# A change to a kernel

A Trainium2 kernel in raw Bass. Each change is traced through the code before it is run; then its result is given, and at the end why.

## The inputs

The reference program's inputs, by name, type and shape:

~~~text
x: float32 [4, 512, 256]
cond_1024: float32 [4, 256]
L0_cond_adaln_mamba_w: float32 [256, 768]
L0_cond_adaln_mamba_b: float32 [768]
L0_cond_adaln_mlp_w: float32 [256, 768]
L0_cond_adaln_mlp_b: float32 [768]
L0_cond_mlp_w1: float32 [256, 512]
L0_cond_mlp_w2: float32 [256, 512]
L0_cond_mlp_w3: float32 [512, 256]
L0_cond_fwd_in_w: float32 [256, 1024]
L0_cond_fwd_xproj_w: float32 [512, 640]
L0_cond_fwd_dt_bias: float32 [512]
L0_cond_fwd_A_log: float32 [512, 64]
L0_cond_fwd_D: float32 [512]
L0_cond_fwd_out_w: float32 [512, 256]
L0_cond_bwd_in_w: float32 [256, 1024]
L0_cond_bwd_xproj_w: float32 [512, 640]
L0_cond_bwd_dt_bias: float32 [512]
L0_cond_bwd_A_log: float32 [512, 64]
L0_cond_bwd_D: float32 [512]
L0_cond_bwd_out_w: float32 [512, 256]
L1_cond_mat_qkv_w: float32 [768, 256]
L1_cond_q_bias: float32 [256]
L1_cond_v_bias: float32 [256]
L1_cond_scale_mul: float32 [1, 16, 1, 1]
L1_cond_proj_w: float32 [256, 256]
L1_cond_proj_b: float32 [256]
L1_cond_ada_w: float32 [1536, 256]
L1_cond_ada_b: float32 [1536]
L1_cond_fc1_w: float32 [1024, 256]
L1_cond_fc1_b: float32 [1024]
L1_cond_fc2_w: float32 [256, 1024]
L1_cond_fc2_b: float32 [256]
~~~

## The kernel

This version passes the check below. Parts that the changes do not touch are left out, as marked.

~~~python
from contextlib import ExitStack
import concourse.bass as bass
from concourse import mybir
F32 = mybir.dt.float32
BF16 = mybir.dt.bfloat16
ALU = mybir.AluOpType
ACT = mybir.ActivationFunctionType
AX = mybir.AxisListType
P = 128
B = 4
L = 512
D = 256
DI = 512
NS = 64
HID = 512
FF = 1024
H = 16
HD = D // H
TT = L // P
KD = D // P
KI = DI // P
KH = HID // P
KF = FF // P
LANE = 32
HG = P // LANE
NG = H // HG
STEPS = TT * NG
UNITS = TT * H
LEAD = 31
LEAD_BANKS = 6
S_BANKS = 3
T_BANKS = HG
S_STEP = 3
PERIODS = UNITS // HG
S_PERIODS = (UNITS - LEAD) // S_STEP
Q_MAX_PERIOD = {HG * g - 2: g for g in range(1, NG)}
LANES_PERIOD = {HG * (g + 1) + 1: g for g in range(NG - 1)}
TURN_PERIODS = sorted(list(Q_MAX_PERIOD) + list(LANES_PERIOD)) + [PERIODS]
PAIR = 2
PAIRS = KI // PAIR
ROWS = 4
TURNS = NS // ROWS
HALF = ROWS // 2
SLOTS = 2
BATCH_ROWS = 2 * NS
TILE_CREDIT = SLOTS * KI
WEIGH_CREDIT = HALF * PAIRS + 1
LN_BANK = 6
O_BANK = 4
Y_TURN_AT = (61, 62)
V_BANK = 2
QK_BANK = 4
TURN_BANK = 6
LATE_TURN_AT = {1: 1, 4: 2, 7: 3}
INFLOW_BANKS = 2
GUEST_BANK = 2
SUM_LAG = KI + 2
DT_CAP = 30.0
IN_AT = (0, 1, 2, 4, 5, 6, 8, 9, 10, 12, 13, 14, 16, 17, 18, 20)
TANH_AT = (3, 6, 8, 11, 14, 16, 19, 22)
C_AT = (21, 22, 24, 25)
C_COPY_AT = 26
DT_AT = ((27, 28, 29, 30), (34, 35, 36, 37), (38, 40, 41, 42), (43, 44, 45, 46))
DT_CAP_AT = (31, 38, 43, 47)
DT_EXP_AT = (33, 40, 45, 49)
DT_LOG_AT = (34, 41, 46, 50)
DT_READY_AT = (34, 41, 46, 50)
DTX_AT = (35, 42, 47, 51)
B_TOK_AT = (48, 49, 50, 51)
B_COPY_AT = 53
DTX_TURN_AT = (52, 55, 56, 58)
DTX_COPY_AT = (54, 57, 58, 60)
AHEAD_STATS_AT = (8, 9, 10, 11)
AHEAD_AGGR_AT = 12
AHEAD_VAR_AT = 13
AHEAD_POWER_AT = 14
AHEAD_NORM_AT = (16, 17, 18, 19)
AHEAD_TURN_AT = (23, 31)
AHEAD_SHIFT_AT = (25, 33)
EPS_MAMBA = 1e-5
EPS_LN = 1e-6
EPS_NORM = 1e-12
MAX_SCALE_MUL = 4.605170185988092
SHIFT, SCALE = 0, 1
GATE_MAMBA, GATE_MLP, GAMMA1, GAMMA2 = range(4)
Q_BIAS, V_BIAS, PROJ_B, FC2_B = range(4)
INPUTS = {
# ... lines 88 to 109 left out
def build(nc, inp, out):
    ctx = ExitStack()
    with ctx:
        def sb(name, shape, dtype=F32):
            return ctx.enter_context(nc.sbuf_tensor(name, shape, dtype))
        def sem(name):
            return ctx.enter_context(nc.semaphore(name))
# ... lines 117 to 156 left out
        dtx = part
        x_ssm, x_mlp = [part[:, 2 * i:2 * i + 2, :].rearrange("p r l -> p (r l)").rearrange("p (t d) -> p t d", d=D) for i in range(2)]
        x_att = x_ssm
        x_out = x_mlp
        c_t = sb("c_t", [NS, L])
        dtx_tok = sb("dtx_tok", [P, 2, TT, DI])
# ... lines 163 to 167 left out
        c_spill = nc.dram_tensor("c_spill", [2 * B, TURNS, 2, HALF * L], F32).ap()
        gate_spill = nc.dram_tensor("gate_spill", [B, 4 * D], F32).ap()
# ... lines 170 to 185 left out
        v_ones = silu_z[:, 1, :, :].rearrange("p k (h e) -> p k h e", e=LANE)
        qk_pad = decay[:, :, :].rearrange("p r l -> p (r l)").rearrange("p (t g c) -> p t g c", t=TT, g=2 * NG)
        norm_sq = sb("norm_sq", [P, TT, 2 * H])
        norm = norm_sq
# ... lines 190 to 201 left out
        banks = [ctx.enter_context(nc.psum_tensor(f"bank{i}", [P, 512], F32))[:] for i in range(8)]
# ... lines 203 to 283 left out
        w3_gated = sem("w3_gated")
        proj_gated = sem("proj_gated")
        fc2_gated = sem("fc2_gated")
        res_ready = sem("res_ready")
# ... lines 288 to 305 left out
        scores_mm = sem("scores_mm")
        neg_ready = sem("neg_ready")
        q_max_turned = sem("q_max_turned")
        q_max_ready = sem("q_max_ready")
# ... lines 310 to 314 left out
        sum_inv_ready = sem("sum_inv_ready")
        o_ready = sem("o_ready")
        o_turned = sem("o_turned")
        o_t_ready = sem("o_t_ready")
# ... lines 319 to 321 left out
        FIRST = ["cond", "mod_w", "mod_b", "gate_w", "gate_b"]
        SSM = ["dt_b", "a_log", "d_skip", "out_w"]
        REST = ["w3", "qkv_w", "row_b", "scale_mul", "proj_w", "fc1_b"]
# ... lines 325 to 327 left out
        ROW_INPUTS = ("gate_b", "row_b", "scale_mul")
        def load(eng, name, signal):
            src = inp[name].partition_broadcast(P) if name in ROW_INPUTS else inp[name]
            if name == "scale_mul":
                src = inp[name][0, :].partition_broadcast(P)
            eng.dma_start(home[name], src).then_inc(signal, 16)
        RES = 4
        x_of = [x_in, x_ssm, x_mlp, x_att, x_out]
        x_rows = inp["x"].rearrange("b (t p) d -> b p t d", p=P)
        out_rows = out.rearrange("b (t p) d -> b p t d", p=P)
        def lead_last(bank):
            return max(u for u in range(LEAD) if u % LEAD_BANKS == bank)
        def score_slot(u):
            n = u - LEAD
            return n + sum(p < n // S_STEP for p in TURN_PERIODS)
        def turn_slot(p):
            return min(p + 1, S_PERIODS) * S_STEP + TURN_PERIODS.index(p)
        def score_bank(u):
            return banks[u % LEAD_BANKS] if u < LEAD else banks[ring_bank(score_slot(u))]
        def ring_bank(slot):
            return (slot + 1) % S_BANKS
        def turn_bank(p):
            return banks[ring_bank(turn_slot(p))]
        def t_bank(v):
            return S_BANKS + (v + T_BANKS - 1) % T_BANKS
        def t_head(v):
            return (LEAD + v // HG * S_STEP + 2 + v % HG) % HG
        block = ctx.enter_context(nc.Block())
        @block.sync
        def _(sp):
# ... lines 358 to 361 left out
            def load_in(d, kc):
                sp.dma_start(in_w[:, kc, :], inp["in_w"][d][:, kc, :]).then_inc(in_loaded, 16)
            def load_xproj(d, kc):
                sp.dma_start(xproj_w[:, kc, :], inp["xproj_w"][d][:, kc, :]).then_inc(xproj_loaded, 16)
            def load_fc1(kc):
                sp.dma_start(fc1_w[:, kc, :], inp["fc1_w"][:, kc, :]).then_inc(fc1_loaded, 16)
            def load_w12(w):
                sp.dma_start(w12[:, w, :, :], inp["w12"][:, w, :, :]).then_inc(w12_loaded, 16)
            def spill(n):
                sp.wait_ge(c_t_ready, n + 1)
                sp.dma_start(c_spill[n:n + 1].rearrange("a m h (j l) -> (a m h j) l", l=L), c_t[:]).then_inc(c_spilled, 16)
            def spread_rows(b, r):
                n, m, half = b * 2 + r // NS, r % NS // ROWS, r % ROWS // HALF
                sp.wait_ge(weighed, (b * BATCH_ROWS + r - HALF) * PAIRS + WEIGH_CREDIT)
                sp.dma_start(c_rows[:, half, :, :].rearrange("p j l -> p (j l)"),
                             c_spill[n:n + 1, m, half, :].partition_broadcast(P)).then_inc(c_loaded[half], 16)
# ... lines 378 to 396 left out
            def batch(b, last):
# ... lines 398 to 428 left out
                if not last:
                    sp.wait_ge(lanes_turned, (b + 1) * NG)
                    sp.wait_ge(fc1_mm, (b + 1) * KF)
                    for kc in range(KD):
# ... lines 433 to 442 left out
        def _(pool):
# ... lines 444 to 457 left out
            def prepare(n, d, s):
                if s in DTX_AT:
                    k = DTX_AT.index(s)
                    pool.wait_ge(dt_ready, n * KI + k + 1)
                    pool.tensor_tensor(dtx[:, k, :], dt[:, d, k, :], xs[:, k, :], ALU.mult).then_inc(dtx_ready, 1)
            def look_ahead(b, s):
                if s == AHEAD_POWER_AT:
                    pool.wait_ge(ahead_var, b + 1)
                    pool.tensor_tensor(rstd[:], var_eps[:], minus_half[:].to_broadcast([P, TT]), ALU.pow).then_inc(ahead_power, 1)
            def weigh(b, r):
                pool.wait_ge(c_loaded[r % ROWS // HALF], (b * 2 * TURNS + r // ROWS + 1) * 16)
                c_row = c_rows[:, r % ROWS // HALF, r % HALF, :].unsqueeze(1).to_broadcast([P, PAIR, L])
                for h in range(PAIRS if r < BATCH_ROWS - 1 else PAIRS - 1):
                    at = r % SLOTS * KI + h * PAIR
                    pair = states[:, at:at + PAIR, :]
                    pool.wait_ge(scanned, (b * BATCH_ROWS + r) * KI + (h + 1) * PAIR + TILE_CREDIT)
                    pool.tensor_tensor(pair, pair, c_row, ALU.mult).then_inc(weighed, 1)
# ... lines 475 to 478 left out
            def batch(b, last):
# ... lines 480 to 496 left out
                pool.wait_ge(pads_zero, b + 1)
                key_lanes = qk_pad[:, :, NG:2 * NG, :].rearrange("p t g (h e) -> p t (g h) e", e=LANE)
                pool.memset(key_lanes[:, :, :, HD:HD + 1], -1.0).then_inc(pads_ready, 1)
                pool.memset(v_ones, 1.0).then_inc(ones_ready, 1)
                pool.wait_ge(res_ready, (b + 1) * TT)
                pool.wait_ge(qk_unit, (b + 1) * TT)
                pool.tensor_tensor(proj_g, proj_w[:], gate[:, GAMMA1, :].unsqueeze(1).to_broadcast([P, KD, D]),
                                   ALU.mult).then_inc(proj_gated, 1)
                for i, (g, bias) in enumerate([(GAMMA1, PROJ_B), (GAMMA2, FC2_B)]):
                    pool.tensor_tensor(bias_g[:, i, :], row_b[0:1, bias, :], gate[0:1, g, :], ALU.mult).then_inc(proj_gated, 1)
                pool.wait_ge(fc2_loaded, (b + 1) * 16)
                pool.tensor_tensor(fc2_w, fc2_w, gate[:, GAMMA2, :].unsqueeze(1).to_broadcast([P, KF, D]),
# ... lines 509 to 512 left out
        def _(act):
# ... lines 514 to 521 left out
                def shift(t):
                    act.wait_ge(ln_turned, n + t + 1)
                    for f in range(KD):
                        act.activation(h_t[:, f, t * P:(t + 1) * P], banks[LN_BANK + t % 2][:, f * P:(f + 1) * P], ACT.Identity,
                                       bias=mod[:, i, SHIFT, f, b:b + 1], scale=mod[:, i, SCALE, f, b:b + 1]).then_inc(ln_ready, 1)
# ... lines 527 to 534 left out
            def copy_rows(b, i, t):
                if i:
                    act.activation(x_of[i + 1][:, t, :], banks[t][:, 0:D], ACT.Copy).then_inc(res_copied, 1)
# ... lines 538 to 568 left out
            def look_ahead(b, s):
                if s == AHEAD_SHIFT_AT[1]:
                    act.wait_ge(ahead_turned, (b + 1) * KD)
                    act.activation(h_ssm[:, 1, :], guest[0], ACT.Identity, bias=mod[:, 0, SHIFT, 1, b:b + 1],
                                   scale=mod[:, 0, SCALE, 1, b:b + 1]).then_inc(h_high_ready, 1)
# ... lines 574 to 595 left out
            def batch(b, last):
# ... lines 597 to 617 left out
                def root(t):
                    act.wait_ge(norm_sq_ready, b * TT + t + 1)
                    act.activation(norm[:, t, :], norm_sq[:, t, :], ACT.Sqrt).then_inc(norm_ready, 1)
# ... lines 621 to 629 left out
                for i in range(2):
                    act.wait_ge(v_mm, b * TT + 2 * i + 2)
                    act.activation(v_ones[:, 2 * i:2 * i + 2, :, 0:HD],
                                   banks[V_BANK + i].rearrange("p (t h e) -> p t h e", t=2, e=HD), ACT.Copy).then_inc(v_ready, 1)
                for i in range(1, 2 * NG):
                    g = i // 2
                    act.wait_ge(qk_turned, b * 2 * NG + i + 1)
                    to = k_t[:, g, :] if i % 2 else q_t[:, g, :]
                    act.activation(to, banks[TURN_BANK + i % 2], ACT.Copy).then_inc(qk_t_ready, 1)
                def lanes(g):
                    act.wait_ge(pv_mm, (b * NG + g + 1) * TT)
                    act.activation(o_lanes[:, g, :], banks[7], ACT.Copy).then_inc(lanes_ready, 1)
                act.wait_ge(q_max_turned, b * NG + 1)
                act.activation(q_t[:, 0, :], banks[7], ACT.Copy).then_inc(q_max_ready, 1)
                for v in range(UNITS):
                    g, at = v // STEPS, v % STEPS
                    act.wait_ge(scores_t_mm, b * UNITS + v + 1)
                    if v >= len(probs_t):
                        act.wait_ge(pv_mm, b * NG * TT + (v - len(probs_t)) // HG + 1)
                    act.activation(probs_t[v % len(probs_t)], banks[t_bank(v)], ACT.Exp,
                                   scale=-1.0).then_inc(probs_t_ready, 1)
                    if g and at == HG - 1:
                        lanes(g - 1)
                lanes(NG - 1)
                act.wait_ge(o_turned, b + 1)
                act.activation(o_t[:, 1, :], banks[O_BANK + 1], ACT.Copy).then_inc(o_t_ready, 1)
# ... lines 656 to 665 left out
        def _(pe):
# ... lines 667 to 695 left out
            def ln_turn(b, i, t):
                n = (b * 3 + i - 1) * TT + t
                pe.wait_ge(ln_norm, n + 1)
                if t > 1:
                    pe.wait_ge(ln_ready, (n - 1) * KD)
                for f in range(KD):
                    last = pe.transpose(banks[LN_BANK + t % 2][:, f * P:(f + 1) * P], x_norm[:, t, f * P:(f + 1) * P], ident[:])
                last.then_inc(ln_turned, 1)
            def ln_wait(b, i, t):
                pe.wait_ge(ln_ready, ((b * 3 + i - 1) * TT + t + 1) * KD)
            def ln(b, i):
                for t in range(TT):
                    ln_turn(b, i, t)
                ln_wait(b, i, TT - 1)
            def halves(to, lhs, rhs, h, start, stop):
                out = None
                for half in h:
                    c = slice(half * L // 2, (half + 1) * L // 2)
                    out = pe.matmul(to[:, c], lhs, rhs[:, c], start=start and half == 0, stop=stop, skip_group_check=True)
                return out
# ... lines 716 to 800 left out
            def turn_inflow(b, r, k):
                row = b * BATCH_ROWS + r
                d = r // NS
                if k == 0:
                    pe.wait_ge(inflow_tok_ready, row + 1)
                pe.wait_ge(scanned, row * KI + k - INFLOW_BANKS + 1 + TILE_CREDIT)
                to = banks[k % INFLOW_BANKS]
                for t in range(TT - 1):
                    pe.transpose(to[:, t * P:(t + 1) * P], inflow_tok[:, r % SLOTS, t, k * P:(k + 1) * P], ident[:])
                pe.matmul(to[:, (TT - 1) * P:TT * P], dtx_tok[:, d, TT - 1, k * P:(k + 1) * P],
                          b_diag[:, r % SLOTS, :], start=True, stop=True).then_inc(inflow_turned, 1)
            def sum_up(b, r, k):
                if r == BATCH_ROWS - 1 and k >= PAIR:
                    pe.wait_ge(weighed_last, b * PAIR + k - PAIR + 1)
                elif k % PAIR == 0:
                    pe.wait_ge(weighed, (b * BATCH_ROWS + r) * PAIRS + k // PAIR + 1 + WEIGH_CREDIT)
                for t in range(TT):
                    last = pe.matmul(banks[KI + t][:, k * P:(k + 1) * P], states[:, r % SLOTS * KI + k, t * P:(t + 1) * P],
                                     ident[:], is_transpose=True, start=False, stop=True, skip_group_check=True)
                last.then_inc(summed, 1)
            def skip_term(b, d, t):
                if d == 1:
                    pe.wait_ge(y_ready, b * 2 * TT + t + 1)
                for k in range(KI):
                    last = pe.matmul(banks[KI + t][:, k * P:(k + 1) * P], xs[:, k, t * P:(t + 1) * P], d_diag[:, d, k, :],
                                     start=(k == 0), stop=True, skip_group_check=True)
                if t == TT - 1:
                    last.then_inc(skip_summed, 1)
# ... lines 829 to 850 left out
            def turn_low(b, k):
                if k < 2:
                    pe.wait_ge(dtx_tok_ready, (b * 2 + (2 if b == B - 1 else 3)) * KI)
                else:
                    pe.wait_ge(y_low_ready, b * KI + k - 1)
                for t in range(TT):
                    last = pe.transpose(guest[k % 2][:, t * P:(t + 1) * P], y_tok[:, 0, t, k * P:(k + 1) * P], ident[:])
                last.then_inc(y_low_turned, 1)
            def project(d, t):
                for k in range(KI):
                    last = pe.matmul(banks[t][:, 0:D], y_chan[d][:, k, t * P:(t + 1) * P], out_w[:, d, k, :],
                                     start=(d == 0 and k == 0), stop=(d == 1 and k == KI - 1))
                if d == 1:
                    last.then_inc(res_mm, 1)
            def turn_high(b, t):
                pe.wait_ge(y_ready, (b * 2 + 1) * TT + t + 1)
                for k in range(KI):
                    last = pe.transpose(banks[KI + t][:, k * P:(k + 1) * P], y_tok[:, 1, t, k * P:(k + 1) * P], ident[:])
                last.then_inc(y_turned, 1)
            def add_rows(t, x, bias=None):
                pe.matmul(banks[t][:, 0:D], ident[:], x[:, t, :], start=True, stop=False)
                if bias is not None:
                    pe.matmul(banks[t][:, 0:D], ident[0:1, 0:1].to_broadcast([1, P]), bias_g[:, bias, :], start=False, stop=False)
            def residual_tile(t, lhs, rhs, steps):
                for c in range(steps):
                    last = pe.matmul(banks[t][:, 0:D], lhs(c, t), rhs(c), start=False, stop=(c == steps - 1))
                last.then_inc(res_mm, 1)
            for at in range(NS):
                look_ahead(0, at, None)
            for at in range(NS):
                prepare(0, 0, at, first=True)
            def batch(b, last):
                pe.wait_ge(res_copied, b * 3 * TT)
                for r in range(BATCH_ROWS):
                    scan_row(b, r, last)
                r = BATCH_ROWS - 1
                turn_low(b, 2)
                turn_low(b, 3)
                sum_up(b, r - 1, 2)
                sum_up(b, r - 1, 3)
                pe.wait_ge(scanned, ((b + 1) * BATCH_ROWS - 1) * KI + 3 + TILE_CREDIT)
                pe.wait_ge(y_low_ready, (b + 1) * KI)
                project(0, 0)
                sum_up(b, r, 0)
                sum_up(b, r, 1)
                sum_up(b, r, 2)
                sum_up(b, r, 3)
                project(0, 1)
                turn_high(b, 0)
                project(0, 2)
                turn_high(b, 1)
                project(0, 3)
                turn_high(b, 2)
                turn_high(b, 3)
                for t in range(TT):
                    pe.wait_ge(y_high_ready, b * TT + t + 1)
                    project(1, t)
                ln(b, 1)
                pe.wait_ge(rest_loaded, 16 * len(REST))
                pe.wait_ge(w12_loaded, 32 * (b + 1))
                for m in range(KH):
                    for w in range(2):
                        for kc in range(KD):
                            last = pe.matmul(banks[m + w * KH], w12[:, w, kc, m * P:(m + 1) * P], h_t[:, kc, :],
                                             start=(kc == 0), stop=(kc == KD - 1))
                        last.then_inc(mlp_mm, 1)
                pe.wait_ge(mlp_silu, (b + 1) * KH)
                for t in range(TT):
                    add_rows(t, x_ssm)
                pe.wait_ge(mlp_ready, (b + 1) * KH)
                pe.wait_ge(w3_gated, b + 1)
                for t in range(TT):
                    if t == TT - 1:
                        ln_turn(b, 2, 0)
                    residual_tile(t, lambda c, t: ab[:, c, t * P:(t + 1) * P], lambda c: w3[:, c, :], KH)
                ln_turn(b, 2, 1)
                for t in range(TT):
                    ln_wait(b, 2, t)
                    pe.wait_ge(res_copied, b * 3 * TT + t + 1)
                    if t > 1:
                        pe.wait_ge(k_ready, b * TT + t - 1)
                    for kc in range(KD):
                        last = pe.matmul(banks[QK_BANK + t % 2], h_t[:, kc, t * P:(t + 1) * P], qkv_w[:, kc, 0:2 * D],
                                         start=(kc == 0), stop=(kc == KD - 1))
                    last.then_inc(qk_mm, 1)
                    if t == 0:
                        ln_turn(b, 2, 2)
                        ln_turn(b, 2, 3)
                def value_tile(t):
                    to = banks[V_BANK + t // 2][:, t % 2 * D:(t % 2 + 1) * D]
                    pe.matmul(to, ident[0:1, 0:1].to_broadcast([1, P]), row_b[0:1, V_BIAS, :], start=True, stop=False,
                              skip_group_check=True)
                    for kc in range(KD):
                        last = pe.matmul(to, h_t[:, kc, t * P:(t + 1) * P], qkv_w[:, kc, 2 * D:3 * D], start=False,
                                         stop=(kc == KD - 1), skip_group_check=True)
                    last.then_inc(v_mm, 1)
                for t in range(TT):
                    value_tile(t)
                def turn_heads(g):
                    for i in range(2):
                        if g:
                            pe.wait_ge(qk_t_ready, b * (2 * NG - 1) + 2 * (g - 1) + i)
                        for t in range(TT):
                            pe.wait_ge(qk_unit, b * TT + t + 1)
                            last = pe.transpose(banks[TURN_BANK + i][:, t * P:(t + 1) * P], qk_pad[:, t, i * NG + g, :], ident[:])
                        last.then_inc(qk_turned, 1)
                turn_heads(0)
                pe.wait_ge(q_t_first, b + 1)
                def slot_free(x):
                    if x < S_BANKS:
                        pe.wait_ge(neg_ready, b * UNITS + lead_last(ring_bank(x)) + 1)
                        return
                    owner = x - S_BANKS
                    for k, p in enumerate(TURN_PERIODS):
                        if turn_slot(p) == owner:
                            if p in Q_MAX_PERIOD:
                                pe.wait_ge(q_max_ready, b * NG + Q_MAX_PERIOD[p] + 1)
                            else:
                                pe.wait_ge(o_ready, b * NG + LANES_PERIOD[p] + 1)
                            return
                    for u in range(LEAD, UNITS):
                        if score_slot(u) == owner:
                            pe.wait_ge(neg_ready, b * UNITS + u + 1)
                def scores(u):
                    t, g, i = u % STEPS // HG, u // STEPS, u % HG
                    if u >= LEAD:
                        slot_free(score_slot(u))
                    elif u >= LEAD_BANKS:
                        pe.wait_ge(neg_ready, b * UNITS + u - LEAD_BANKS + 1)
                    elif u in (V_BANK, V_BANK + 1):
                        pe.wait_ge(v_ready, b * TT // 2 + u - V_BANK + 1)
                    if u % STEPS == 0:
                        pe.wait_ge(qk_t_ready, b * (2 * NG - 1) + 2 * g + 1)
                    a = slice(i * LANE, (i + 1) * LANE)
                    pe.matmul(score_bank(u), q_t[a, g, t * P:(t + 1) * P], k_t[a, g, :], start=True,
                              stop=True).then_inc(scores_mm, 1)
                def turn_q_max(g, to):
                    pe.wait_ge(neg_ready, b * UNITS + (g + 1) * STEPS)
                    for t in range(TT):
                        last = pe.transpose(to[:, t * P:(t + 1) * P], qk_pad[:, t, g, :], ident[:])
                    last.then_inc(q_max_turned, 1)
                def scores_t(v):
                    g, kt, i = v // STEPS, v % STEPS // HG, t_head(v)
                    if v % STEPS == 0:
                        pe.wait_ge(q_max_ready, b * NG + g + 1)
                    if v == 0:
                        pe.wait_ge(qk_t_ready, (b + 1) * (2 * NG - 1))
                    elif v < T_BANKS:
                        pe.wait_ge(neg_ready, b * UNITS + lead_last(t_bank(v)) + 1)
                    else:
                        pe.wait_ge(probs_t_ready, b * UNITS + v - T_BANKS + 1)
                    a = slice(i * LANE, (i + 1) * LANE)
                    pe.matmul(banks[t_bank(v)], k_t[a, g, kt * P:(kt + 1) * P], q_t[a, g, :], start=True,
                              stop=True).then_inc(scores_t_mm, 1)
                def weigh(j):
                    g, kt = j // TT, j % TT
                    pe.wait_ge(probs_t_ready, b * UNITS + (j + 1) * HG)
                    if g and kt == 0:
                        pe.wait_ge(lanes_ready, b * NG + g)
                    for v in range(j * HG, (j + 1) * HG):
                        i = t_head(v)
                        last = pe.matmul(banks[7][i * LANE:(i + 1) * LANE, :], v_ones[:, kt, g * HG + i, :],
                                         probs_t[v % len(probs_t)], start=(kt == 0),
                                         stop=(kt == TT - 1), tile_position=(0, i * LANE))
                    last.then_inc(pv_mm, 1)
                def turn_lanes(g, to):
                    pe.wait_ge(lanes_ready, b * NG + g + 1)
                    for t in range(TT):
                        last = pe.transpose(to[:, t * P:(t + 1) * P], o_lanes[:, g, t * P:(t + 1) * P], ident[:])
                    last.then_inc(lanes_turned, 1)
                for u in range(LEAD):
                    scores(u)
                    if u in LATE_TURN_AT:
                        turn_heads(LATE_TURN_AT[u])
                    if u == STEPS + LEAD_BANKS - 1:
                        pe.wait_ge(qk_t_ready, (b + 1) * (2 * NG - 1))
                        turn_q_max(0, banks[7])
                for j in range(PERIODS):
                    v, u = j * HG, LEAD + j * S_STEP
                    if j < S_PERIODS:
                        scores(u)
                        scores_t(v)
                        scores(u + 1)
                        scores_t(v + 1)
                        if j:
                            scores(u + 2)
                    else:
                        scores_t(v)
                        scores_t(v + 1)
                    scores_t(v + 2)
                    scores_t(v + 3)
                    if j == 0:
                        scores(u + 2)
                    if j:
                        weigh(j - 1)
                    if j in TURN_PERIODS:
                        slot_free(turn_slot(j))
                        if j in Q_MAX_PERIOD:
                            turn_q_max(Q_MAX_PERIOD[j], turn_bank(j))
                        else:
                            turn_lanes(LANES_PERIOD[j], turn_bank(j))
                weigh(PERIODS - 1)
                slot_free(turn_slot(PERIODS))
                turn_lanes(NG - 1, turn_bank(PERIODS))
                pe.wait_ge(o_ready, (b + 1) * NG)
                for t in range(TT):
                    for f in range(KD):
                        last = pe.transpose(banks[O_BANK + f][:, t * P:(t + 1) * P], o_rows[:, t, f * P:(f + 1) * P], ident[:])
                last.then_inc(o_turned, 1)
                pe.wait_ge(proj_gated, (b + 1) * 3)
                for t in range(TT):
                    add_rows(t, x_mlp, 0)
                pe.wait_ge(o_t_ready, (b + 1) * KD)
                for t in range(TT):
                    residual_tile(t, lambda c, t: o_t[:, c, t * P:(t + 1) * P], lambda c: proj_g[:, c, :], KD)
                ln(b, 3)
                pe.wait_ge(fc1_loaded, 16 * KD * (b + 1))
                for m in range(KF):
                    if m == KH:
                        pe.wait_ge(res_copied, (b * 3 + 2) * TT)
                    for kc in range(KD):
                        last = pe.matmul(banks[(m + KH) % KF], fc1_w[:, kc, m * P:(m + 1) * P], h_t[:, kc, :],
                                         start=(kc == 0), stop=(kc == KD - 1))
                    last.then_inc(fc1_mm, 1)
                for t in range(TT):
                    pe.wait_ge(fc1_ready, b * KF + KH + t + 1)
                    add_rows(t, x_att, 1)
                pe.wait_ge(fc2_gated, b + 1)
                for t in range(TT):
                    residual_tile(t, lambda c, t: gelu_h[:, c, t * P:(t + 1) * P], lambda c: fc2_w[:, c, :], KF)
            for b in range(B):
                batch(b, b == B - 1)
        @block.vector
        def _(dve):
            dve.wait_ge(first_loaded, 16 * len(FIRST))
            dve.wait_ge(mod_mm, 1)
            dve.tensor_tensor(mod[:].rearrange("p i w f b -> p (i w f) b"),
                              banks[0][:, 0:16 * B].rearrange("p (g b) -> p g b", b=B),
                              mod_b[:].rearrange("p i w f -> p (i w f)").unsqueeze(2).to_broadcast([P, 16, B]),
                              ALU.add).then_inc(mod_sum, 1)
            dve.wait_ge(mod_sum, 1)
            one_plus = mod[:, :, SCALE, :, :].rearrange("p i f b -> p i (f b)")
            dve.tensor_scalar(one_plus, one_plus, 1.0, None, ALU.add).then_inc(mod_ready, 1)
            dve.wait_ge(mod_ready, 1)
            ssm_mod = mod[:, 0, :, :, :].rearrange("p w f b -> p (w f b)")
            dve.tensor_scalar(ssm_mod, ssm_mod, 0.5, None, ALU.mult).then_inc(mod_ready, 1)
            for b in range(B):
                for g in range(4):
                    u = b * 4 + g
                    dve.wait_ge(gate_mm, u + 1)
                    dve.tensor_tensor(gate_all[:, b, g, :], banks[1 + u % 4][:, 0:D], gate_b[:, g, :],
                                      ALU.add).then_inc(gate_ready, 1)
            dve.wait_ge(a_exp_done, 1)
            dve.tensor_scalar(a_neg[:], a_exp[:], -1.0, None, ALU.mult).then_inc(a_ready, 1)
            dve.wait_ge(rest_loaded, 16 * len(REST))
            dve.tensor_scalar(scale_cap[:], scale_mul[:], MAX_SCALE_MUL, None, ALU.min).then_inc(cap_ready, 1)
            dve.wait_ge(gate_ready, 4 * B)
            dve.wait_ge(mod_ready, 2)
            dve.wait_ge(q_scale_ready, 1)
            dve.wait_ge(sign_ready, 1)
            dve.sem_inc(scanned, TILE_CREDIT)
            def spread(b, i, t, eps):
                n = (b * 3 + i) * TT + t
                dve.wait_ge(ln_stat, n + 1)
                dve.bn_aggr(mean_var[:, t, :], stats[:, t, :]).then_inc(ln_aggr, 1)
                dve.wait_ge(ln_aggr, n + 1)
                dve.tensor_scalar(var_eps[:, t:t + 1], mean_var[:, t, 1:2], eps, None, ALU.add).then_inc(ln_var, 1)
            def normalise(b, i, t, x):
                n = (b * 3 + i) * TT + t
                dve.wait_ge(ln_std, n + 1)
                dve.reciprocal(rstd[:, t:t + 1], std[:, t:t + 1]).then_inc(ln_rstd, 1)
                dve.wait_ge(ln_rstd, n + 1)
                dve.scalar_tensor_tensor(x_norm[:, t, :], x, mean_var[:, t, 0:1], rstd[:, t:t + 1].to_broadcast([P, D]),
                                         ALU.subtract, ALU.mult).then_inc(ln_norm, 1)
            def gated_ln(b, g, eps):
                for t in range(TT):
                    n = b * TT + t
                    dve.wait_ge(res_mm, b * RES * TT + t + 1)
                    dve.tensor_tensor(gated[:, t, :], banks[t][:, 0:D], gate[:, g, :], ALU.mult).then_inc(res_gated, 1)
                    if t:
                        spread(b, 0, t - 1, eps)
                    dve.wait_ge(res_gated, n + 1)
                    dve.tensor_tensor(x_ssm[:, t, :], x_in[:, t, :], gated[:, t, :], ALU.add).then_inc(res_ready, 1)
                    if t:
                        normalise(b, 0, t - 1, x_ssm[:, t - 1, :])
                    dve.wait_ge(res_ready, n + 1)
                    dve.bn_stats(stats[:, t, :], x_ssm[:, t, :]).then_inc(ln_stat, 1)
                spread(b, 0, TT - 1, eps)
                normalise(b, 0, TT - 1, x_ssm[:, TT - 1, :])
            def summed_ln(b, i, eps):
                for t in range(TT):
                    dve.wait_ge(res_mm, (b * RES + i) * TT + t + 1)
                    dve.bn_stats(stats[:, t, :], banks[t][:, 0:D]).then_inc(ln_stat, 1)
                    if t:
                        normalise(b, i, t - 1, banks[t - 1][:, 0:D])
                    spread(b, i, t, eps)
                normalise(b, i, TT - 1, banks[TT - 1][:, 0:D])
            def prepare(n, d, s):
                if s in TANH_AT:
                    m = TANH_AT.index(s)
                    dve.wait_ge(tanh_ready, n * 2 * KI + m + 1)
                    to = xs[:, m, :] if m < KI else silu_z[:, d, m - KI, :]
                    dve.scalar_tensor_tensor(to, part[:, m % KI, :], 1.0, guest[m % 2], ALU.add, ALU.mult).then_inc(in_ready, 1)
                if s == C_COPY_AT:
                    dve.wait_ge(c_mm, n + 1)
                    dve.tensor_copy(c_t[:], guest[0][0:NS, :]).then_inc(c_t_ready, 1)
                if s in DT_CAP_AT:
                    k = DT_CAP_AT.index(s)
                    dve.wait_ge(dt_mm, n * KI + k + 1)
                    dve.tensor_scalar(part[:, k, :], guest[(k + 1) % 2], dt_b[:, d, k:k + 1], DT_CAP,
                                      ALU.add, ALU.min).then_inc(dt_capped, 1)
                if s in DT_READY_AT:
                    k = DT_READY_AT.index(s)
                    dve.wait_ge(dt_log, n * KI + k + 1)
                    dve.scalar_tensor_tensor(dt[:, d, k, :], guest[(k + 1) % 2], dt_b[:, d, k:k + 1], part[:, k, :],
                                             ALU.add, ALU.max).then_inc(dt_ready, 1)
            def look_ahead(b, s):
                if s in AHEAD_STATS_AT:
                    t = AHEAD_STATS_AT.index(s)
                    if t == 0:
                        dve.wait_ge(ahead_loaded, (b + 1) * 16)
                    dve.bn_stats(stats[:, t, :], x_ahead[:, t, :]).then_inc(ahead_stat, 1)
                if s == AHEAD_AGGR_AT:
                    dve.wait_ge(ahead_stat, (b + 1) * TT)
                    for t in range(TT):
                        dve.bn_aggr(mean_var[:, t, :], stats[:, t, :]).then_inc(ahead_aggr, 1)
                if s == AHEAD_VAR_AT:
                    dve.wait_ge(ahead_aggr, (b + 1) * TT)
                    dve.tensor_scalar(var_eps[:], mean_var[:, :, 1], EPS_MAMBA, None, ALU.add).then_inc(ahead_var, 1)
                if s in AHEAD_NORM_AT:
                    t = AHEAD_NORM_AT.index(s)
                    if t == 0:
                        dve.wait_ge(ahead_power, b + 1)
                    dve.scalar_tensor_tensor(x_norm[:, t, :], x_ahead[:, t, :], mean_var[:, t, 0:1],
                                             rstd[:, t:t + 1].to_broadcast([P, D]), ALU.subtract,
                                             ALU.mult).then_inc(ahead_norm, 1)
                if s == AHEAD_SHIFT_AT[0]:
                    dve.wait_ge(ahead_turned, b * KD + 1)
                    dve.tensor_scalar(h_ssm[:, 0, :], guest[1], mod[:, 0, SCALE, 0, b:b + 1],
                                      mod[:, 0, SHIFT, 0, b:b + 1], ALU.mult, ALU.add).then_inc(h_low_ready, 1)
            def scan_row(b, r, tiles):
                row = b * BATCH_ROWS + r
                time = slice(None, None, -1) if r // NS else slice(None)
                for k in tiles:
                    dve.wait_ge(decay_ready, row * KI + k + 1)
                    dve.wait_ge(inflow_turned, row * KI + k + 1 + TILE_CREDIT)
                    dve.wait_ge(summed, (row - SLOTS) * KI + k + 1 + TILE_CREDIT)
                    slot = r % SLOTS * KI + k
                    dve.tensor_tensor_scan(states[:, slot, time], decay[:, slot, time],
                                           banks[k % INFLOW_BANKS][:, time], 0.0, ALU.mult, ALU.add).then_inc(scanned, 1)
            def gate_rows(b, d):
                dve.wait_ge(summed, (b * 2 + d + 1) * NS * KI + TILE_CREDIT)
                for t in range(TT):
                    dve.tensor_tensor(y_tok[:, d, t, :], banks[KI + t], silu_z[:, d, t, :], ALU.mult).then_inc(y_ready, 1)
            for s in range(NS):
                look_ahead(0, s)
            for s in range(NS):
                prepare(0, 0, s)
            def batch(b, last):
                for r in range(BATCH_ROWS):
                    d, s = r // NS, r % NS
                    scan_row(b, r, range(0, PAIR))
                    if d == 0 or not last:
                        if s == TANH_AT[0]:
                            dve.wait_ge(skip_summed, b * 2 + d + 1)
                        if s == C_COPY_AT:
                            dve.wait_ge(c_spilled, (b * 2 + d + 1) * 16)
                        prepare(b * 2 + d + 1, 1 - d, s)
                    if d == 0 and not last:
                        look_ahead(b + 1, s)
                    scan_row(b, r, range(PAIR, KI))
                    if d == 1 and s == 0:
                        gate_rows(b, 0)
                r = BATCH_ROWS - 1
                dve.wait_ge(c_loaded[r % ROWS // HALF], (b + 1) * 2 * TURNS * 16)
                dve.wait_ge(scanned, (b + 1) * BATCH_ROWS * KI + TILE_CREDIT)
                for k in range(PAIR, KI):
                    tile = states[:, r % SLOTS * KI + k, :]
                    dve.tensor_tensor(tile, tile, c_rows[:, r % ROWS // HALF, r % HALF, :], ALU.mult).then_inc(weighed_last, 1)
                gate_rows(b, 1)
                dve.wait_ge(x_loaded, (b + 1) * 16)
                dve.wait_ge(gate_loaded, (b + 1) * 16)
                gated_ln(b, GATE_MAMBA, EPS_MAMBA)
                dve.wait_ge(out_stored, 16 * (b + 1))
                for m in range(KH):
                    dve.wait_ge(mlp_silu, b * KH + m + 1)
                    dve.wait_ge(mlp_mm, (b * KH + m + 1) * 2)
                    dve.tensor_tensor(ab[:, m, :], banks[4 + m], silu_a[:, m, :], ALU.mult).then_inc(mlp_ready, 1)
                summed_ln(b, 1, EPS_LN)
                def sum_squares(t):
                    dve.wait_ge(sq_ready, b * TT + t + 1)
                    dve.tensor_reduce(norm_sq[:, t, :], qk_sq[:, t, :].rearrange("p (h e) -> p h e", e=HD), AX.X,
                                      ALU.add).then_inc(norm_sq_ready, 1)
                def unit(t):
                    dve.wait_ge(norm_ready, b * TT + t + 1)
                    dve.tensor_scalar(norm_max[:, t, :], norm[:, t, :], EPS_NORM, None, ALU.max).then_inc(norm_max_ready, 1)
                    dve.wait_ge(norm_max_ready, b * TT + t + 1)
                    dve.reciprocal(norm_inv[:, t, :], norm_max[:, t, :]).then_inc(norm_inv_ready, 1)
                    dve.wait_ge(norm_inv_ready, b * TT + t + 1)
                    dve.tensor_tensor(norm_inv[:, t, :], norm_inv[:, t, :], qk_scale[:], ALU.mult).then_inc(qk_inv_ready, 1)
                    dve.wait_ge(qk_inv_ready, b * TT + t + 1)
                    pad = qk_pad[:, t, :, :].rearrange("p g (h e) -> p (g h) e", e=LANE)
                    dve.tensor_tensor(pad[:, :, 0:HD], qk[:, t, :].rearrange("p (h e) -> p h e", e=HD),
                                      norm_inv[:, t, :].unsqueeze(2).to_broadcast([P, 2 * H, HD]),
                                      ALU.mult).then_inc(qk_unit, 1)
                dve.wait_ge(pads_ready, b + 1)
                for t in range(TT):
                    dve.wait_ge(qk_mm, b * TT + t + 1)
                    dve.tensor_tensor(qk[:, t, 0:D], banks[QK_BANK + t % 2][:, 0:D], row_b[:, Q_BIAS, :],
                                      ALU.add).then_inc(q_ready, 1)
                    if t:
                        sum_squares(t - 1)
# ... lines 1263 to 1266 left out
                unit(TT - 1)
                dve.wait_ge(qk_turned, b * 2 * NG + 1)
                dve.tensor_copy(q_t[:, 0, :], banks[TURN_BANK]).then_inc(q_t_first, 1)
                def least(u):
                    t, g, i = u % STEPS // HG, u // STEPS, u % HG
                    dve.wait_ge(scores_mm, b * UNITS + u + 1)
                    lane = i * LANE + HD
                    dve.tensor_reduce(qk_pad[:, t, g, lane:lane + 1], score_bank(u), AX.X,
                                      ALU.min).then_inc(neg_ready, 1)
                def divide(g, at):
                    o = at.rearrange("p (t i e) -> p t i e", t=TT, e=LANE)
                    dve.wait_ge(lanes_turned, b * NG + g + 1)
                    dve.reciprocal(sum_inv[:, g % 2, :, :], o[:, :, :, HD]).then_inc(sum_inv_ready, 1)
                    dve.wait_ge(sum_inv_ready, b * NG + g + 1)
                    dve.tensor_tensor(o_rows[:, :, g * HG * HD:(g + 1) * HG * HD].rearrange("p t (i e) -> p t i e", e=HD),
                                      o[:, :, :, 0:HD], sum_inv[:, g % 2, :, :].unsqueeze(3).to_broadcast([P, TT, HG, HD]),
                                      ALU.mult).then_inc(o_ready, 1)
                for u in range(LEAD):
                    least(u)
                for j in range(PERIODS):
                    if j < S_PERIODS:
                        for m in range(S_STEP):
                            least(LEAD + j * S_STEP + m)
                    if j in Q_MAX_PERIOD:
                        g = Q_MAX_PERIOD[j]
                        dve.wait_ge(q_max_turned, b * NG + g + 1)
                        dve.tensor_copy(q_t[:, g, :], turn_bank(j)).then_inc(q_max_ready, 1)
                    if j in LANES_PERIOD:
                        divide(LANES_PERIOD[j], turn_bank(j))
                divide(NG - 1, turn_bank(PERIODS))
                dve.wait_ge(o_turned, b + 1)
                dve.tensor_copy(o_t[:, 0, :], banks[O_BANK]).then_inc(o_t_ready, 1)
# ... lines 1299 to 1301 left out
def kernel(**inputs):
# ... lines 1303 to 1306 left out
    def cut(w):
        return w.reshape(-1, P, *w.shape[1:]).swapaxes(0, 1)
    mamba_w, mlp_w, ada_w = a["L0_cond_adaln_mamba_w"], a["L0_cond_adaln_mlp_w"], a["L1_cond_ada_w"].T
    mamba_b, mlp_b, ada_b = a["L0_cond_adaln_mamba_b"], a["L0_cond_adaln_mlp_b"], a["L1_cond_ada_b"]
    def col(w, i):
        return w[..., i * D:(i + 1) * D]
# ... lines 1313 to 1318 left out
    def both(name):
        return np.stack([cut(a[f"L0_cond_{d}_{name}"]) for d in ("fwd", "bwd")], 1)
# ... lines 1321 to 1345 left out
    for name, shape in INPUTS.items():
        arrays[f"in_{name}"] = np.ascontiguousarray(laid[name]).reshape(shape)
        aps[name] = nc.dram_tensor(f"in_{name}", shape, F32, kind="ExternalInput").ap()
    out = nc.dram_tensor("out", [B, L, D], F32, kind="ExternalOutput").ap()
# ... lines 1350 to 1353 left out
~~~

## The check

Each version is built for the chip and then run in the instruction-level simulator with its race detector on. The run must end, and the outputs must be finite and agree with the reference within bounds. A version can fail by a data race, a semaphore race, a deadlock, NaN or inf, wrong values, a read of memory that it has not written, or a refusal by the build. The simulator fills memory that was never written with NaN and refuses most reads of bytes that still belong to an earlier tile.

## Change 1, to the kernel above

~~~diff
--- before.py
+++ after.py
@@ -1050,16 +1050,21 @@
                         else:
                             turn_lanes(LANES_PERIOD[j], turn_bank(j))
                 weigh(PERIODS - 1)
+                pe.wait_ge(proj_gated, (b + 1) * 3)
+                rows = [t for t in reversed(range(TT)) if t != ring_bank(turn_slot(PERIODS))]
+                pe.wait_ge(neg_ready, (b + 1) * UNITS)
+                add_rows(rows[0], x_mlp, 0)
                 slot_free(turn_slot(PERIODS))
                 turn_lanes(NG - 1, turn_bank(PERIODS))
+                pe.wait_ge(o_ready, (b + 1) * NG - 1)
+                add_rows(rows[1], x_mlp, 0)
+                add_rows(rows[2], x_mlp, 0)
                 pe.wait_ge(o_ready, (b + 1) * NG)
                 for t in range(TT):
                     for f in range(KD):
                         last = pe.transpose(banks[O_BANK + f][:, t * P:(t + 1) * P], o_rows[:, t, f * P:(f + 1) * P], ident[:])
                 last.then_inc(o_turned, 1)
-                pe.wait_ge(proj_gated, (b + 1) * 3)
-                for t in range(TT):
-                    add_rows(t, x_mlp, 0)
+                add_rows(ring_bank(turn_slot(PERIODS)), x_mlp, 0)
                 pe.wait_ge(o_t_ready, (b + 1) * KD)
                 for t in range(TT):
                     residual_tile(t, lambda c, t: o_t[:, c, t * P:(t + 1) * P], lambda c: proj_g[:, c, :], KD)
~~~

### Trace

1. The diff, in order.
   - After `weigh(PERIODS - 1)`: `pe.wait_ge(proj_gated, (b + 1) * 3)` moves up, and a list `rows` is formed.
   - A wait on `neg_ready` at `(b + 1) * UNITS`, then `add_rows(rows[0], x_mlp, 0)`.
   - After `turn_lanes(NG - 1, ...)`: a wait on `o_ready` at `(b + 1) * NG - 1`, then `add_rows` for `rows[1]` and `rows[2]`.
   - After the o transposes: the loop over four tiles becomes one `add_rows` on the turn's bank. Buffers touched: banks 0 to 3, `x_mlp`, `bias_g`, `ident`.

2. Bank numbers. `TURN_PERIODS` is [2, 5, 6, 9, 10, 13, 16] and `S_PERIODS` is (64-31)/3 = 11. `turn_slot(16)` = 33+6 = 39 and `ring_bank(39)` = 40 % 3 = 1. So `rows` is [3, 2, 0], and the last call takes tile 1. Each of the four tiles gets exactly one `add_rows` per batch in this phase.

3. Is bank 3 free at the first `add_rows`? It is not a ring bank but a T bank. `t_bank(61)` = 3 + 64 % 4 = 3, so its last tenant is `scores_t(61)`, read by ACT's Exp. `weigh(15)` waits `probs_t_ready` at `b * UNITS + 64`, and ACT adds one per v in order, so the Exp of v=61 is complete at 62. The wait precedes the new matmul in PE's stream. Older score tenants of bank 3 (u=3, 9, 15, 21, 27) were read by `least`, covered by `neg_ready` at 64(b+1). Bank 3 is closed by the wait inside `weigh(15)`.

4. Bank 2 at `rows[1]`. Its last slots are 34 (a score) and 37 (`turn_slot(10)` = 33+4, the q max of g=3; 38 % 3 = 2). Score slots end at u=63: n=32, four turn periods below 10, slot 36, bank 1. Slot 34's reader is covered by `neg_ready` at 64(b+1). Slot 37 is read by DVE's `tensor_copy(q_t[:, 3, :], ...)`, which raises `q_max_ready` to 4b+4. `scores_t(48)` on PE waits `b * NG + 3 + 1`. Bank 2 is free.

5. Bank 0 at `rows[2]`. `turn_slot(13)` = 33+5 = 38 and 39 % 3 = 0: the lanes of g=2. `divide(2)` reads it twice, and the second instruction raises `o_ready`. One increment per g makes 4b+3 after g=2; the new wait is 4(b+1)-1 = 4b+3. For b=0 that is 3, for b=3 it is 15. Only `divide` among the printed lines increments it, all on DVE, so no other increment can stand in for g=2. The first `add_rows` did not touch bank 0, so nothing precedes this wait.

6. Bank 1. `slot_free(39)` has owner 36, so it waits for u=63, as before. `turn_lanes(3)` writes bank 1 and `divide(3)` reads it while PE writes banks 2 and 0. The Trainium skill's PSUM page says two engines on one bank and quadrant collide, while different banks are clean; these differ. `add_rows(1)` comes after `o_ready` at 4b+4, so `divide(3)` has finished.

7. Can an open accumulation be disturbed? The same page says a starting matmul clears the written bits of its whole bank in the quadrants written. After `add_rows(3)` PE writes banks 1, 2, 0, 4, 5, then 1, before `residual_tile`. None re-enters 3, 2 or 0. Bank 1 gets its transposes before its own start. The bias matmul has start=False directly after its start=True in every tile, so the residual adds onto both terms.

8. Operands. `proj_gated` gets 1+2 = 3 per batch, the last two from the `bias_g` writes, and is awaited before the first use. `proj_g` is still read only later. `x_mlp` is written by `copy_rows(b, 1, t)`, and the qk loop on PE waited `res_copied` up to `b * 12 + 4`. Between the new and old places of the read no printed line writes `part`. Shapes are unchanged.

9. A cycle? Pool's `proj_gated` needs `res_ready`, `qk_unit` and `pads_zero`; the printed ones come long before. `neg_ready` 64 needs scores and turns already issued. `o_ready` 4b+3 needs `lanes_turned` 4b+3, issued at j=13, and DVE does not stand behind `turn_lanes(3)` before it. ACT's `lanes(3)` needs `pv_mm` from `weigh(15)`, already issued. No wait points forward.

10. Weighing. Parts of `batch` are left out, but the PE lines of this phase are printed. The riskiest access is the start into bank 0 while DVE divides; `pe.wait_ge(o_ready, (b + 1) * NG - 1)` closes it, and `probs_t_ready` in `weigh(15)` closes bank 3. No fault remains open, so the forecast is a pass.

Verdict before the run: it passes the check (chance of passing: 95 in 100).

### Result

The version passed the check. It also gave the right result on a Trainium2 chip.

## Why change 1 passed

A near version failed with a data race:

~~~text
PsumBankConflict: PSUM bank conflict (core 0): PE WRITE(bank0) and the earlier DVE READ(bank0) both use PSUM bank 0, partitions 0-31, and nothing orders them: the earlier instruction is DVE instruction #772 and engine PE is only synchronized with DVE instructions through #770.
Prior Instruction I-38774 : DVE TensorTensor wait:S[sum_inv_ready]>=3 out=[dt.float32@states_set+128:[[4096, 128], [256, 4], [1, 64]]] in=[dt.float32@bank0_set:[[512, 128], [32, 16], [1, 16]], dt.float32@sum_inv_set:[[32, 128], [1, 16], [0, 16]]] op=AluOpType.mult  update:S[o_ready]++1
[cut]
~~~

From that version to this one:

~~~diff
--- before.py
+++ after.py
@@ -1052,5 +1052,5 @@
                 weigh(PERIODS - 1)
                 pe.wait_ge(proj_gated, (b + 1) * 3)
-                rows = [t for t in range(TT) if t != ring_bank(turn_slot(PERIODS))]
+                rows = [t for t in reversed(range(TT)) if t != ring_bank(turn_slot(PERIODS))]
                 pe.wait_ge(neg_ready, (b + 1) * UNITS)
                 add_rows(rows[0], x_mlp, 0)
~~~

The riskiest spot is bank 0. `turn_slot(13)` = 38 and `ring_bank(38)` = 0, so `divide(2)` still reads bank 0 after the last `least`. The wait `neg_ready` at `(b + 1) * UNITS` says nothing about `divide(2)`, which runs later on DVE.

In this version `rows` is [3, 2, 0]. The early call writes bank 3, whose last reader, the Exp of v=61, is covered by `weigh(15)`'s wait for `probs_t_ready` at 64(b+1). Bank 0 comes after `pe.wait_ge(o_ready, (b + 1) * NG - 1)`, that is 4b+3, which the second instruction of `divide(2)` supplies.

The near version's list was [0, 2, 3], so `add_rows(0, ...)` came before that wait. The message names DVE #772, `wait:S[sum_inv_ready]>=3`, reading bank0 and updating `o_ready`: that is `divide(2)` in batch 0. PE was synchronized only through #770. The PE instruction is not named; it is likely the first matmul of `add_rows(0, ...)`. The kernel before the change was safe because all its `add_rows` followed `o_ready` at 4(b+1).

The rule comes from the message, and the Trainium skill's PSUM page agrees: two engines must not use one bank and quadrant at once, so their accesses need an order.

The trace in hindsight. The forecast was right. Step 5 decided it, with step 3 for bank 3: slot 38 lies in bank 0, `divide(2)` brings `o_ready` to 4b+3, and `rows[2]` is written after that wait. Step 10 named this same access as the riskiest, and the near run's failure confirms the choice. Recounted: slots 34, 36, 37, 38 and 39 fall in banks 2, 1, 2, 0 and 1; `t_bank(61)` is 3. The result settles the doubt about a cycle in step 9 for the simulator run, and the chip gave the right result. Steps 8 and 9 rest on printed lines only for `part` and `pads_zero`; other lines of `batch` are left out.

To carry over. When accumulation starts are moved ahead of a wait in a kernel that rotates PSUM banks, compute for each moved write which instruction last reads that bank and whether a wait already passed covers that reader. The order of the tiles can decide this alone.
